# A change to a kernel

A Trainium2 kernel in raw Bass. Each change is traced through the code before it is run; then its result is given, and at the end why.

## The inputs

From the reference program:

~~~python
kernel_name = 'mk_vit_tower_d1_tok_img1024_r4_d382f7'
~~~

The reference program's inputs, by name, type and shape:

~~~text
x: float32 [16, 3, 96, 96]
L0_tok_W: float32 [256, 768]
L0_tok_b: float32 [256]
L0_attn_ln1_w: float32 [256]
L0_attn_ln1_b: float32 [256]
L0_attn_ln2_w: float32 [256]
L0_attn_ln2_b: float32 [256]
L0_attn_att_tmk: float32 [1, 1, 256]
L0_attn_att_tmv: float32 [1, 1, 256]
L0_attn_att_tmr: float32 [1, 1, 256]
L0_attn_time_decay: float32 [256]
L0_attn_time_first: float32 [256]
L0_attn_Wk: float32 [256, 256]
L0_attn_Wv: float32 [256, 256]
L0_attn_Wr: float32 [256, 256]
L0_attn_Wo: float32 [256, 256]
L0_attn_ffn_tmk: float32 [1, 1, 256]
L0_attn_ffn_tmr: float32 [1, 1, 256]
L0_attn_Wkey: float32 [1024, 256]
L0_attn_Wrec: float32 [256, 256]
L0_attn_Wval: float32 [256, 1024]
L0_ffn_w_gate: float32 [768, 256]
L0_ffn_w_up: float32 [768, 256]
L0_ffn_w_down: float32 [256, 768]
~~~

## The kernel

This version passes the check below. Parts that the changes do not touch are left out, as marked.

~~~python
import concourse.bass as bass
from concourse import mybir
from contextlib import ExitStack
P = 128
D = 256
FB = D // P
IMGS, TOK = 16, 36
NT = IMGS * TOK
PATCH = 3 * 16 * 16
PK = PATCH // P
WARM = 12
WARM2, WARM3 = 6, 10
WARM4, WARM5 = 8, 14
PIECES = 3
CH = 2
CI = IMGS // CH
CT = NT // CH
TP = TOK + 1
PW = CI * TP
HK = 1024 // P
FF = 768
FK = FF // P
QB = 32
NQB = FF * D // P // QB
LN_EPS = 1e-5
NEG = -1e38
RND = 1.5 * 2.0 ** 23
WTOP = 1024.0
QMAX = 32767.0
TINY = 1e-12
VECS = ["L0_tok_b", "L0_attn_ln1_w", "L0_attn_ln1_b", "L0_attn_ln2_w", "L0_attn_ln2_b", "L0_attn_att_tmk",
        "L0_attn_att_tmv", "L0_attn_att_tmr", "L0_attn_time_decay", "L0_attn_time_first", "L0_attn_ffn_tmk",
        "L0_attn_ffn_tmr"]
def build(nc, patches_d, vecs_d, wtok_d, wk_d, wv_d, wr_d, wo_d, wrec_d, wkey_d, wval_d, wgate_d, wup_d,
# ... lines 35 to 37 left out
    ALU = mybir.AluOpType
    ACT = mybir.ActivationFunctionType
    AX = mybir.AxisListType
    ctx = ExitStack()
    with ctx:
        def sb(name, *shape, dtype=fp32):
            return ctx.enter_context(nc.sbuf_tensor(name, list(shape), dtype))
        def sem(name):
            return ctx.enter_context(nc.semaphore(name))
        front = sb("front", P, PK * (NT + D))
        patches = front[:, 0:PK * NT].rearrange("p (c k t) -> p c k t", c=CH, k=PK)
        wtok = front[:, PK * NT:PK * (NT + D)].rearrange("p (k n) -> p k n", k=PK)
# ... lines 50 to 59 left out
        tok_b, ln1_w, ln1_b, ln2_w, ln2_b, tmk, tmv, tmr, decay, first, ftmk, ftmr = (
            vecs[:, i, :] for i in range(len(VECS)))
# ... lines 62 to 73 left out
        dev = sb("dev", P, FB, NT)
# ... lines 75 to 77 left out
        hn = sb("hn", P, FB, IMGS, TP)
        dm = sb("dm", P, FB, NT)
        xk, xv, xr = (sb(n, P, FB, NT) for n in ("xk", "xv", "xr"))
        PT = FB * IMGS * TP
        arena = sb("arena", P, 12 * PT)
        def padded(i, n=1):
            return arena[:, i * PT:(i + n) * PT].rearrange("p (b i t) -> p b i t", i=IMGS, t=TP)
# ... lines 85 to 90 left out
        def plain(i):
            return arena[:, i * PT:i * PT + FB * NT].rearrange("p (b t) -> p b t", t=NT)
# ... lines 93 to 96 left out
        tmp = sb("tmp", P, FB, NT)
        def big(i):
            return arena[:, i * FK * NT:(i + 1) * FK * NT].rearrange("p (k t) -> p k t", t=NT)
        gate, up, sig = big(0), big(1), big(2)
        def half(t, n, dtype):
            w = FK * NT // 2
            return t[:, n * w:(n + 1) * w].bitcast(dtype).rearrange("p (k t) -> p k t", t=NT)
# ... lines 104 to 118 left out
        ps = ctx.enter_context(nc.psum_tensor("ps", [P, 8, 512], fp32))
# ... lines 120 to 122 left out
        dma = {n: sem(n) for n in names}
# ... lines 124 to 129 left out
        (tok_done, mean_done, var_done, k_done, v_done, r_done, o_done, rec_done, key_done, val_done) = (
            sem(n) for n in ("tok_done", "mean_done", "var_done", "k_done", "v_done", "r_done", "o_done",
                             "rec_done", "key_done", "val_done"))
        gate_done, up_done, down_done = sem("gate_done"), sem("up_done"), sem("down_done")
        h_ready, dev_ready, sq_ready, ln_ready, rstd_ready = (
            sem(n) for n in ("h_ready", "dev_ready", "sq_ready", "ln_ready", "rstd_ready"))
        norm_ready, x0_ready, hn_ready, dm_ready, mix_ready = (
            sem(n) for n in ("norm_ready", "x0_ready", "hn_ready", "dm_ready", "mix_ready"))
        kp_ready, v_ready, z_ready, abs_ready, ea_ready = (
            sem(n) for n in ("kp_ready", "v_ready", "z_ready", "abs_ready", "ea_ready"))
# ... lines 140 to 158 left out
        tq_ready, uq_ready, prod_ready, oq_ready, ohi_ready, olo_ready, out_sc_ready, out_ready = (
            sem(n) for n in ("tq_ready", "uq_ready", "prod_ready", "oq_ready", "ohi_ready", "olo_ready",
                             "out_sc_ready", "out_ready"))
        def cols(t, c):
            return t[:, :, c * CT:(c + 1) * CT]
        def imgs(t, c, b=None):
            t = cols(t, c) if b is None else t[:, b, c * CT:(c + 1) * CT]
            return t.rearrange("p b (i t) -> p b i t" if b is None else "p (i t) -> p i t", t=TOK)
        def now(t, c, b=None):
            s = slice(c * CI, (c + 1) * CI)
            return t[:, :, s, 1:TP] if b is None else t[:, b, s, 1:TP]
        def before(t, c, b=None):
            s = slice(c * CI, (c + 1) * CI)
            return t[:, :, s, 0:TOK] if b is None else t[:, b, s, 0:TOK]
        def run(t, c, b):
            return t[:, b, c * CI:(c + 1) * CI, :].rearrange("p i t -> p (i t)")
        def bank(n, count=1):
            return ps[:, n, 0:CT] if count == 1 else ps[:, n:n + count, 0:CT]
        def bank_imgs(n):
            return ps[:, n:n + 2, 0:CT].rearrange("p b (i t) -> p b i t", t=TOK)
        def twice(ap):
            return ap.unsqueeze(1).to_broadcast([P, FB, CT])
        TOKB, MEAN1, VAR1 = (0, 2), (4, 5), (6, 7)
        KB, VB, RB = (0, 6), (2, 0), (4, 2)
        WTB = (0, 1, 0, 1, 0, 1, 0, 1, 2)
        OB, MEAN2, VAR2, RECB, KEYB, VALB = (6, 0), (2, 0), (3, 1), (4, 0), (2, 3), (6, 4)
        MEAN3, VAR3 = (6, 2), (7, 3)
        MEAN, VAR = (MEAN1, MEAN2, MEAN3), (VAR1, VAR2, VAR3)
        MXT, TOPB = 6, 7
        block = ctx.enter_context(nc.Block())
        @block.sync
        def _(sp):
            for j in range(PIECES):
                s = slice(j * PK // PIECES, (j + 1) * PK // PIECES)
                sp.dma_start(wtok[:, s, :], wtok_d[:, s, :]).then_inc(dma["in_wtok%d" % j], 16)
                sp.dma_start(patches[:, 0, s, :], patches_d[:, 0, s, :]).then_inc(dma["in_patch0_%d" % j], 16)
            sp.dma_start(patches[:, 1, :, :], patches_d[:, 1, :, :]).then_inc(dma["in_patch1"], 16)
            sp.dma_start(wk[:, :, :], wk_d).then_inc(dma["in_wk"], 16)
            sp.dma_start(wv[:, :, :], wv_d).then_inc(dma["in_wv"], 16)
            sp.dma_start(wr[:, :, :], wr_d).then_inc(dma["in_wr"], 16)
            sp.dma_start(wo[:, :, :], wo_d).then_inc(dma["in_wo"], 16)
            sp.dma_start(wrec[:, :, :], wrec_d).then_inc(dma["in_wrec"], 16)
            sp.dma_start(wkey[:, :, :], wkey_d).then_inc(dma["in_wkey"], 16)
            sp.dma_start(wval[:, :, :], wval_d).then_inc(dma["in_wval"], 16)
            for i, w in enumerate((wgate_d, wup_d, wdown_d)):
                sp.dma_start(ffn_raw[:, i, :], w).then_inc(dma["in_ffn%d" % i], 16)
            for c in range(CH):
                for m in range(FB):
                    sp.wait_ge(out_ready, FB * c + m + 1)
                    sp.dma_start(out_d[:, m, c * CT:(c + 1) * CT], x0[:, m, c * CT:(c + 1) * CT])\
                        .then_inc(dma["stored"], 16)
            sp.wait_ge(dma["stored"], 16 * CH * FB)
        @block.gpsimd
        def _(pool):
# ... lines 213 to 218 left out
            pool.affine_select(out=ident[:, :], in_=ident[:, :], compare_op=ALU.not_equal, fill=1.0, base=0,
                               pattern=[[-1, P]], channel_multiplier=1).then_inc(ident_ready, 1)
            pool.memset(hn[:, :, :, 0:1], 0.0).then_inc(const_ready, 1)
            pool.memset(kp[:, :, :, 0:1], NEG).then_inc(const_ready, 1)
            for j in (0, 1):
# ... lines 224 to 226 left out
            def divide(i):
                w3 = ffn_raw[:, i, :].rearrange("p (n q) -> p n q", q=QB)
                pool.wait_ge(binv_ready, i + 1)
                pool.tensor_tensor(w3, w3, binv[:, i, :].unsqueeze(2).to_broadcast([P, NQB, QB]),
                                   ALU.mult).then_inc(wdiv_ready, 1)
            def rescale(i):
                w3 = ffn_raw[:, i, :].rearrange("p (n q) -> p n q", q=QB)
                pool.wait_ge(wround_ready, i + 1)
                pool.wait_ge(brel_ready, i + 1)
                pool.tensor_tensor(w3, w3, bmax[:, i, :].unsqueeze(2).to_broadcast([P, NQB, QB]),
                                   ALU.mult).then_inc(wq_ready, 1)
            def bonus(c):
                pool.wait_ge(exp23_ready, c + 1)
                pool.wait_ge(v_ready, c + 1)
                pool.tensor_tensor(imgs(tmp, c), now(ex[3], c), imgs(v, c), ALU.mult).then_inc(n2_ready, 1)
            def outer_norm(c):
                pool.wait_ge(rstd_ready, c + 1)
                pool.tensor_tensor(cols(x0, c), cols(dev, c), twice(lnr[:, c, 0, :]), ALU.mult)\
                    .then_inc(x0_ready, 1)
            def bring(c):
                pool.wait_ge(exp01_ready, c + 1)
                pool.wait_ge(v_ready, c + 1)
                pool.tensor_tensor(now(ev, c), now(ex[1], c), imgs(v, c), ALU.mult).then_inc(ev_ready, 1)
            def numerator(c):
                pool.wait_ge(n2_ready, c + 1)
                pool.wait_ge(part_ready, 2 * c + 2)
                pool.tensor_tensor(cols(num, c), cols(num, c), cols(tmp, c), ALU.add).then_inc(num_ready, 1)
# ... lines 254 to 261 left out
            def hx(c):
                pool.wait_ge(x1_ready, c + 1)
                pool.tensor_tensor(cols(h, c), cols(h, c), cols(x0, c), ALU.add).then_inc(hx_ready, 1)
            def squares(c):
                for m in range(HK):
                    pool.wait_ge(relu_ready, HK * c + m + 1)
                    t = hidden[:, m, c * CT:(c + 1) * CT]
                    pool.tensor_tensor(t, t, t, ALU.mult).then_inc(hid_ready, 1)
            hx(0)
            divide(0)
# ... lines 272 to 284 left out
        def _(act):
            act.dma_start(vecs[:, :, :], vecs_d).then_inc(dma["in_vecs"], 16)
            act.preload_act_table_set("natural_log_exp_and_others")
            act.wait_ge(dma["in_vecs"], 16)
            act.activation(wneg[:, :], decay, ACT.Exp).then_inc(wneg_ready, 1)
            act.wait_ge(const_ready, 4)
            def embed(c, b):
                act.wait_ge(tok_done, FB * c + b + 1)
                act.activation(h[:, b, c * CT:(c + 1) * CT], bank(TOKB[c] + b), ACT.Identity,
                               bias=tok_b[:, b:b + 1]).then_inc(h_ready, 1)
            def square(n, c):
                act.wait_ge(dev_ready, CH * n + c + 1)
                act.activation(cols(sq, c), cols(dev, c), ACT.Square).then_inc(sq_ready, 1)
            def rstd(n, c):
                act.wait_ge(var_done, CH * n + c + 1)
                t = lnr[:, c, 0, :]
                act.activation(t, bank(VAR[n][c]), ACT.Ln, bias=eps1[:, :]).then_inc(ln_ready, 1)
                if n == 0:
                    act.activation(lnr[:, c, 1, :], bank(VAR[n][c]), ACT.Ln, bias=eps2[:, :],
                                   scale=1.0 + LN_EPS).then_inc(ln_ready, 1)
                    t = lnr[:, c, :, :]
                    act.wait_ge(ln_ready, 2 * (c + 1))
                else:
                    act.wait_ge(ln_ready, 2 * CH + CH * (n - 1) + c + 1)
                act.activation(t, t, ACT.Exp, scale=-0.5).then_inc(rstd_ready, 1)
            def affine(n, c):
                act.wait_ge(norm_ready, CH * n + c + 1)
                for b in range(FB):
                    w, o = ((ln1_w, ln1_b), (ln2_w, ln2_b))[n]
                    act.activation(now(hn, c, b), imgs(tmp if n == 0 else dev, c, b), ACT.Identity, bias=o[:, b:b + 1],
                                   scale=w[:, b:b + 1]).then_inc(hn_ready, 1)
            def key_out(c):
                act.wait_ge(k_done, c + 1)
                act.activation(now(kp, c), bank_imgs(KB[c]), ACT.Copy).then_inc(kp_ready, 1)
            def value_out(c):
                act.wait_ge(v_done, c + 1)
                act.activation(cols(v, c), bank(VB[c], 2), ACT.Copy).then_inc(v_ready, 1)
            def receptance_out(c):
                act.wait_ge(r_done, c + 1)
                act.activation(cols(z, c), bank(RB[c], 2), ACT.Copy).then_inc(z_ready, 1)
                act.activation(cols(ea, c), bank(RB[c], 2), ACT.Abs).then_inc(abs_ready, 1)
                act.wait_ge(abs_ready, c + 1)
                act.activation(cols(ea, c), cols(ea, c), ACT.Exp, scale=-1.0).then_inc(ea_ready, 1)
            def exps01(c):
                act.wait_ge(arg01_ready, c + 1)
                act.activation(now(ex01, c), now(ex01, c), ACT.Exp).then_inc(exp01_ready, 1)
            def exps23(c):
                act.wait_ge(diff_ready, FB * (c + 1))
                act.activation(now(ex[2], c), now(ex[3], c), ACT.Relu).then_inc(arg2_ready, 1)
                act.wait_ge(arg2_ready, c + 1)
                act.activation(now(ex[3], c), now(ex[3], c), ACT.Relu, scale=-1.0).then_inc(arg3_ready, 1)
                act.wait_ge(arg3_ready, c + 1)
                act.activation(now(ex23, c), now(ex23, c), ACT.Exp, scale=-1.0).then_inc(exp23_ready, 1)
            def lnden(c):
                act.wait_ge(scaled_ready, c + 1)
                act.activation(cols(den, c), cols(den, c), ACT.Ln).then_inc(lnden_ready, 1)
            def quot(c):
                act.wait_ge(logq_ready, c + 1)
                act.activation(cols(den, c), cols(den, c), ACT.Exp).then_inc(quot_ready, 1)
            def weights_out(g0, g1):
                flat = ffn_hi[:, :, :].rearrange("p a b -> p (a b)")
                for g in range(g0, g1):
                    act.wait_ge(wt_done, g + 1)
                    act.activation(flat[:, g * 512:(g + 1) * 512], ps[:, WTB[g], :], ACT.Copy)\
                        .then_inc(wt_hi_ready, 1)
            def soft(c):
                act.wait_ge(rec_done, c + 1)
                act.wait_ge(logq_ready, c + 1)
                act.wait_ge(scaled_ready, c + 1)
                act.activation(cols(z, c), bank(RECB[c], 2), ACT.Copy).then_inc(z_ready, 1)
                act.activation(cols(ea, c), bank(RECB[c], 2), ACT.Abs).then_inc(abs_ready, 1)
                act.wait_ge(abs_ready, CH + c + 1)
                act.activation(cols(ea, c), cols(ea, c), ACT.Exp, scale=-1.0).then_inc(ea_ready, 1)
                act.wait_ge(ea_ready, CH + c + 1)
                act.activation(cols(ea, c), cols(ea, c), ACT.Ln, bias=1.0).then_inc(soft_ready, 1)
            def recsig(c):
                act.wait_ge(logsig_ready, c + 1)
                act.activation(cols(ea, c), cols(ea, c), ACT.Exp).then_inc(recsig_ready, 1)
            def relu(c, m):
                act.wait_ge(key_done, HK * c + m + 1)
                if c == 0 and m == 0:
                    act.wait_ge(tok_done, FB * CH)
                act.activation(hidden[:, m, c * CT:(c + 1) * CT], bank(KEYB[m % 2]), ACT.Relu)\
                    .then_inc(relu_ready, 1)
            embed(0, 0)
            embed(0, 1)
            square(0, 0)
            embed(1, 0)
            rstd(0, 0)
            affine(0, 0)
            embed(1, 1)
            square(0, 1)
            key_out(0)
            rstd(0, 1)
            value_out(0)
            exps01(0)
            affine(0, 1)
            exps23(0)
            receptance_out(0)
            key_out(1)
            lnden(0)
            quot(0)
            value_out(1)
            receptance_out(1)
            exps01(1)
            exps23(1)
            square(1, 0)
            rstd(1, 0)
            lnden(1)
            affine(1, 0)
            quot(1)
            soft(0)
            for m in range(4):
                relu(0, m)
            square(1, 1)
            recsig(0)
            relu(0, 4)
            relu(0, 5)
            rstd(1, 1)
            relu(0, 6)
            affine(1, 1)
            relu(0, 7)
            soft(1)
            relu(1, 0)
            recsig(1)
            for m in range(1, 4):
                relu(1, m)
            square(2, 0)
            for m in range(4, 6):
                relu(1, m)
            rstd(2, 0)
            for m in range(6, HK):
                relu(1, m)
# ... lines 418 to 423 left out
            def evacuate(dst, i, done, ready, m):
                for c in range(CH):
                    act.wait_ge(done, CH * m + c + 1)
                    act.activation(dst[:, m, c * CT:(c + 1) * CT], bank((CH * m + c) % 6), ACT.Copy,
                                   scale=wrow[:, i, m:m + 1]).then_inc(ready, 1)
            def to_int(dst, src, i, m, ready):
                act.activation(dst[:, m, :], src[:, m, :], ACT.Copy, scale=fac[:, i:i + 1]).then_inc(ready, 1)
            act.wait_ge(wrow_ready, 3 * 2)
            for m in range(FK):
# ... lines 433 to 451 left out
        def _(dve):
            def round_weights(i):
                dve.wait_ge(dma["in_ffn%d" % i], 16)
                w3 = ffn_raw[:, i, :].rearrange("p (n q) -> p n q", q=QB)
                dve.tensor_reduce(bmax[:, i, :], w3, AX.X, ALU.max, apply_absolute_value=True)\
                    .then_inc(bmax_ready, 1)
                dve.wait_ge(bmax_ready, i + 1)
                dve.tensor_scalar(bmax[:, i, :], bmax[:, i, :], 1.0 / 7.0, TINY, ALU.mult, ALU.max)\
                    .then_inc(bscale_ready, 1)
                dve.wait_ge(bscale_ready, i + 1)
                dve.reciprocal(binv[:, i, :], bmax[:, i, :]).then_inc(binv_ready, 1)
            def row_scales(i):
                blocks = FK if i < 2 else FB
                s3 = bmax[:, i, :].rearrange("p (m n) -> p m n", m=blocks)
                dve.tensor_reduce(wrow[:, i, 0:blocks], s3, AX.X, ALU.max).then_inc(wrow_ready, 1)
                dve.wait_ge(wrow_ready, 2 * i + 1)
                dve.reciprocal(wrinv[:, i, 0:blocks], wrow[:, i, 0:blocks]).then_inc(wrinv_ready, 1)
                dve.wait_ge(wrinv_ready, i + 1)
                dve.scalar_tensor_tensor(s3, s3, WTOP, wrinv[:, i, 0:blocks].unsqueeze(2)
                                         .to_broadcast([P, blocks, NQB // blocks]), ALU.mult, ALU.mult)\
                    .then_inc(brel_ready, 1)
                dve.tensor_scalar(wrow[:, i, 0:blocks], wrow[:, i, 0:blocks], 1.0 / WTOP, None, ALU.mult)\
                    .then_inc(wrow_ready, 1)
            def weights_low(g0, g1):
                flat, low = (t[:, :, :].rearrange("p a b -> p (a b)") for t in (ffn_hi, ffn_lo))
                for g in range(g0, g1):
                    s = slice(g * 512, (g + 1) * 512)
                    dve.wait_ge(wt_hi_ready, g + 1)
                    dve.tensor_tensor(low[:, s], ps[:, WTB[g], :], flat[:, s], ALU.subtract)\
                        .then_inc(wt_lo_ready, 1)
            def round_weights2(i):
                dve.wait_ge(wdiv_ready, i + 1)
                dve.tensor_scalar(ffn_raw[:, i, :], ffn_raw[:, i, :], RND, RND, ALU.add, ALU.subtract)\
                    .then_inc(wround_ready, 1)
            def deviation(n, c):
                src = x0 if n == 1 else h
                dve.wait_ge(mean_done, CH * n + c + 1)
                dve.tensor_tensor(cols(dev, c), cols(src, c), twice(bank(MEAN[n][c])), ALU.subtract)\
                    .then_inc(dev_ready, 1)
            def normalise(n, c):
                dve.wait_ge(rstd_ready, CH * n + c + 1)
                dst = tmp if n == 0 else dev
                dve.tensor_tensor(cols(dst, c), cols(dev, c), twice(lnr[:, c, 1 if n == 0 else 0, :]), ALU.mult)\
                    .then_inc(norm_ready, 1)
            def shift(n, c):
                dve.wait_ge(hn_ready, FB * (CH * n + c + 1))
                if n == 1:
                    dve.wait_ge(rw_ready, c + 1)
                dve.tensor_tensor(imgs(dm, c), now(hn, c), before(hn, c), ALU.subtract).then_inc(dm_ready, 1)
            def mix(n, c, j):
                dve.wait_ge(dm_ready, CH * n + c + 1)
                dst, m = (((xk, tmk), (xv, tmv), (xr, tmr)) if n == 0 else ((xr, ftmr), (xk, ftmk)))[j]
                for b in range(FB):
                    dve.scalar_tensor_tensor(imgs(dst, c, b), imgs(dm, c, b), m[:, b:b + 1],
                                             before(hn, c, b), ALU.mult, ALU.add).then_inc(mix_ready, 1)
            def maxima(c):
                dve.wait_ge(kp_ready, c + 1)
                for b in range(FB):
                    dve.tensor_tensor_scan(run(pp, c, b), wseg[:, b, :, :].rearrange("p i t -> p (i t)"),
                                           run(kp, c, b), NEG, ALU.add, ALU.max).then_inc(pp_ready, 1)
            def exponents(c):
                dve.wait_ge(pp_ready, FB * (c + 1))
                for b in range(FB):
                    dve.scalar_tensor_tensor(now(ex[0], c, b), before(pp, c, b), wneg[:, b:b + 1],
                                             now(pp, c, b), ALU.add, ALU.subtract)
                dve.tensor_tensor(now(ex[1], c), now(kp, c), now(pp, c), ALU.subtract).then_inc(arg01_ready, 1)
            def bonus_exponents(c):
                for b in range(FB):
                    dve.scalar_tensor_tensor(now(ex[3], c, b), now(kp, c, b), first[:, b:b + 1],
                                             before(pp, c, b), ALU.add, ALU.subtract).then_inc(diff_ready, 1)
            def weight_state(c):
                dve.wait_ge(exp01_ready, c + 1)
                for b in range(FB):
                    dve.tensor_tensor_scan(run(bb, c, b), run(ex[0], c, b), run(ex[1], c, b), 0.0,
                                           ALU.mult, ALU.add).then_inc(state_ready, 1)
            def value_state(c):
                dve.wait_ge(ev_ready, c + 1)
                for b in range(FB):
                    dve.tensor_tensor_scan(run(aa, c, b), run(ex[0], c, b), run(ev, c, b), 0.0,
                                           ALU.mult, ALU.add).then_inc(state_ready, 1)
            def fraction(c):
                dve.wait_ge(exp23_ready, c + 1)
                dve.wait_ge(state_ready, 2 * FB * (c + 1))
                dve.tensor_tensor(imgs(den, c), now(ex[2], c), before(bb, c), ALU.mult).then_inc(part_ready, 1)
                dve.tensor_tensor(imgs(num, c), now(ex[2], c), before(aa, c), ALU.mult).then_inc(part_ready, 1)
                dve.wait_ge(part_ready, 2 * c + 1)
                dve.tensor_tensor(imgs(den, c), imgs(den, c), now(ex[3], c), ALU.add).then_inc(frac_ready, 1)
                dve.wait_ge(frac_ready, c + 1)
                dve.wait_ge(ea_ready, c + 1)
                dve.scalar_tensor_tensor(cols(den, c), cols(ea, c), 1.0, cols(den, c), ALU.add, ALU.mult)\
                    .then_inc(scaled_ready, 1)
            def logq(c):
                dve.wait_ge(lnden_ready, c + 1)
                dve.scalar_tensor_tensor(cols(den, c), cols(z, c), 0.0, cols(den, c), ALU.min, ALU.subtract)\
                    .then_inc(logq_ready, 1)
            def rwkv(c):
                dve.wait_ge(quot_ready, c + 1)
                dve.wait_ge(num_ready, c + 1)
                dve.tensor_tensor(cols(xk, c), cols(num, c), cols(den, c), ALU.mult).then_inc(rw_ready, 1)
            def residual(c):
                dve.wait_ge(o_done, c + 1)
                dve.tensor_tensor(cols(x0, c), cols(x0, c), bank(OB[c], 2), ALU.add).then_inc(x1_ready, 1)
            def logsig(c):
                dve.wait_ge(soft_ready, c + 1)
                dve.scalar_tensor_tensor(cols(ea, c), cols(z, c), 0.0, cols(ea, c), ALU.min, ALU.subtract)\
                    .then_inc(logsig_ready, 1)
            def channel_out(c):
                dve.wait_ge(recsig_ready, c + 1)
                dve.wait_ge(hx_ready, c + 1)
                s = slice(c * CT, (c + 1) * CT)
                for b in range(FB):
                    dve.wait_ge(val_done, FB * c + b + 1)
                    dve.tensor_tensor(xv[:, b, s], ea[:, b, s], bank(VALB[c] + b), ALU.mult)\
                        .then_inc(gated_ready, 1)
                    dve.wait_ge(gated_ready, FB * c + b + 1)
                    dve.tensor_tensor(h[:, b, s], h[:, b, s], xv[:, b, s], ALU.add).then_inc(h2_ready, 1)
            dve.wait_ge(wneg_ready, 1)
            dve.tensor_scalar(wneg[:, :], wneg[:, :], -1.0, None, ALU.mult).then_inc(wneg_ready, 1)
            dve.wait_ge(wneg_ready, 2)
            dve.memset(wseg[:, :, :, 1:TP], 0.0).then_inc(wseg_ready, 1)
            dve.wait_ge(wseg_ready, 1)
            for b in range(FB):
                dve.tensor_scalar(wseg[:, b, :, 1:TP], wseg[:, b, :, 1:TP], wneg[:, b:b + 1], None, ALU.add)\
                    .then_inc(wseg_ready, 1)
            dve.wait_ge(wseg_ready, 1 + FB)
            deviation(0, 0)
            normalise(0, 0)
            dve.wait_ge(const_ready, 10)
            shift(0, 0)
            mix(0, 0, 0)
            deviation(0, 1)
            mix(0, 0, 1)
            mix(0, 0, 2)
            maxima(0)
            exponents(0)
            bonus_exponents(0)
            normalise(0, 1)
            weight_state(0)
            shift(0, 1)
            mix(0, 1, 0)
            value_state(0)
            mix(0, 1, 1)
            mix(0, 1, 2)
            fraction(0)
            maxima(1)
            logq(0)
            exponents(1)
            rwkv(0)
            bonus_exponents(1)
            weight_state(1)
            residual(0)
            value_state(1)
            deviation(1, 0)
            fraction(1)
            normalise(1, 0)
            logq(1)
            shift(1, 0)
            mix(1, 0, 0)
            mix(1, 0, 1)
            rwkv(1)
            round_weights(0)
            logsig(0)
            round_weights(1)
            row_scales(0)
            residual(1)
            round_weights2(0)
            deviation(1, 1)
            row_scales(1)
            round_weights2(1)
            normalise(1, 1)
            shift(1, 1)
            mix(1, 1, 0)
            mix(1, 1, 1)
            round_weights(2)
            row_scales(2)
            round_weights2(2)
            channel_out(0)
            logsig(1)
            deviation(2, 0)
            normalise(2, 0)
            dve.wait_ge(norm_ready, 2 * CH + 1)
            dve.tensor_reduce(mx[:, 0, 0:1], cols(dev, 0), AX.XY, ALU.max, apply_absolute_value=True)\
                .then_inc(mx_ready, 1)
# ... lines 635 to 638 left out
            normalise(2, 1)
            dve.wait_ge(norm_ready, 2 * CH + 2)
            dve.tensor_reduce(mx[:, 0, 1:2], cols(dev, 1), AX.XY, ALU.max, apply_absolute_value=True)\
                .then_inc(mx_ready, 1)
            def reduce_max(i, count, ready, seen):
                dve.wait_ge(ready, seen)
                dve.tensor_reduce(mx1[:, i:i + 1], mx[:, i, 0:count], AX.X, ALU.max).then_inc(mx1_ready, 1)
            def core_max(i):
                dve.wait_ge(mxt_done, i + 1)
                dve.tensor_reduce(top[0:1, i:i + 1], ps[0:1, MXT, 0:P], AX.X, ALU.max).then_inc(top_ready, 1)
            steps = [0]
            def small(ins):
                steps[0] += 1
                ins.then_inc(scale_step, 1)
                dve.wait_ge(scale_step, steps[0])
            def scale(i, one):
                dve.wait_ge(topb_done, i + 1)
                if one is None:
                    small(dve.tensor_scalar(sc[:, i:i + 1], ps[:, TOPB, 0:1], 1.0 / QMAX, TINY, ALU.mult, ALU.max))
                    dve.reciprocal(fac[:, i:i + 1], sc[:, i:i + 1]).then_inc(scale_ready, 1)
                    return
                small(dve.tensor_scalar(sc[:, i:i + 1], ps[:, TOPB, 0:1], one[1], TINY, ALU.mult, ALU.max))
                small(dve.reciprocal(isc[:, i:i + 1], sc[:, i:i + 1]))
                dve.tensor_scalar(fac[:, i:i + 1], isc[:, i:i + 1], one[0], None, ALU.mult).then_inc(scale_ready, 1)
            def worth(i, a, b):
                small(dve.tensor_scalar(raw[:, i:i + 1], a, b, None, ALU.mult))
                small(dve.tensor_scalar(unit[:, i:i + 1], raw[:, i:i + 1], 1.0 / QMAX, None, ALU.mult))
                return raw[:, i:i + 1], unit[:, i:i + 1]
# ... lines 667 to 671 left out
            for c in range(CH):
                dve.tensor_scalar(cols(x_q, c), cols(dev, c), fac[:, 0:1], None, ALU.mult).then_inc(xq_ready, 1)
                dve.wait_ge(xq_ready, c + 1)
                dve.tensor_copy(cols(x_hi, c), cols(x_q, c)).then_inc(xhi_ready, 1)
                dve.wait_ge(xhi_ready, c + 1)
                dve.tensor_tensor(cols(x_lo, c), cols(x_q, c), cols(x_hi, c), ALU.subtract).then_inc(xlo_ready, 1)
            for m in range(FK):
                dve.wait_ge(gate_ready, CH * (m + 1))
# ... lines 680 to 710 left out
            for m in range(FK + 1):
                if m < FK:
                    dve.wait_ge(uq_ready, m + 1)
                    dve.wait_ge(tq_ready, m + 1)
                    dve.tensor_tensor(up[:, m, :], silu_q[:, m, :], up_q[:, m, :], ALU.mult).then_inc(prod_ready, 1)
                if m == 0:
                    by_prod = worth(4, sc[:, 2:3], sc[:, 3:4])
# ... lines 718 to 725 left out
            scale(4, by_prod)
            dve.tensor_scalar(out_sc[:, :], wrow[:, 2, 0:FB], sc[:, 4:5], None, ALU.mult).then_inc(out_sc_ready, 1)
            weights_low(8, 9)
            for m in range(FK):
# ... lines 730 to 735 left out
            for c in range(CH):
                for m in range(FB):
                    dve.wait_ge(down_done, FB * c + m + 1)
                    s = slice(c * CT, (c + 1) * CT)
                    dve.scalar_tensor_tensor(x0[:, m, s], bank(FB * c + m), out_sc[:, m:m + 1], h[:, m, s],
                                             ALU.mult, ALU.add).then_inc(out_ready, 1)
        @block.tensor
        def _(pe):
            def product(dst, w, src, m, c, blocks, rhs=None):
                for k in range(blocks):
                    r = src[:, k, c * CT:(c + 1) * CT] if rhs is None else rhs(k)
                    last = pe.matmul(dst, w[:, k, m * P:(m + 1) * P], r, start=(k == 0), stop=(k == blocks - 1))
                return last
            def embed(c, m):
                for k in range(PK):
                    if c == 0 and m == 0 and k * PIECES % PK == 0:
                        pe.wait_ge(dma["in_wtok%d" % (k * PIECES // PK)], 16)
                        pe.wait_ge(dma["in_patch0_%d" % (k * PIECES // PK)], 16)
                    if c == 1 and m == 0 and k == 0:
                        pe.wait_ge(dma["in_patch1"], 16)
                    last = pe.matmul(bank(TOKB[c] + m), wtok[:, k, m * P:(m + 1) * P], patches[:, c, k, :],
                                     start=(k == 0), stop=(k == PK - 1))
                last.then_inc(tok_done, 1)
            def spread(dst, src, c):
                for k in range(FB):
                    last = pe.matmul(dst, mean_w[:, :], src[:, k, c * CT:(c + 1) * CT], start=(k == 0),
                                     stop=(k == FB - 1))
                return last
            def project(w, src, banks, done, c):
                for m in range(FB):
                    last = product(bank(banks[c] + m), w, src, m, c, FB)
                last.then_inc(done, 1)
            def key_head(c):
                if c == 0:
                    pe.wait_ge(dma["in_wk"], 16)
                    pe.wait_ge(h_ready, FB * CH)
                else:
                    pe.wait_ge(ln_ready, 2 * CH)
                pe.wait_ge(mix_ready, 3 * FB * c + FB)
                project(wk, xk, KB, k_done, c)
            def value_head(c):
                if c == 0:
                    pe.wait_ge(dma["in_wv"], 16)
                else:
                    pe.wait_ge(kp_ready, 1)
                pe.wait_ge(mix_ready, 3 * FB * c + 2 * FB)
                project(wv, xv, VB, v_done, c)
            def receptance_head(c):
                if c == 0:
                    pe.wait_ge(dma["in_wr"], 16)
                    pe.wait_ge(dev_ready, CH)
                else:
                    pe.wait_ge(v_ready, 1)
                pe.wait_ge(mix_ready, 3 * FB * (c + 1))
                project(wr, xr, RB, r_done, c)
            def weights(g0, g1):
                for g in range(g0, g1):
                    i = g // 3
                    pe.wait_ge(wq_ready, i + 1)
                    if g == 0:
                        pe.wait_ge(ident_ready, 1)
                        pe.wait_ge(z_ready, 2 * CH)
                        pe.wait_ge(abs_ready, 2 * CH)
                    if 2 <= g < 8:
                        pe.wait_ge(wt_lo_ready, g - 1)
                    kb, mb = (FB, FK) if i < 2 else (FK, FB)
                    for j in range(4):
                        k, m = divmod(4 * (g % 3) + j, mb)
                        last = pe.transpose(ps[:, WTB[g], j * P:(j + 1) * P],
                                            ffn_raw[:, i, (m * kb + k) * P:(m * kb + k + 1) * P], ident[:, :])
                    last.then_inc(wt_done, 1)
            def wkv_out(c):
                if c == 0:
                    pe.wait_ge(dma["in_wo"], 16)
                pe.wait_ge(kp_ready, CH)
                pe.wait_ge(v_ready, CH)
                pe.wait_ge(rw_ready, c + 1)
                project(wo, xk, OB, o_done, c)
            def warm(count, b):
                for _ in range(count):
                    pe.matmul(ps[:, b, 0:P], mean_w[:, :], mean_w[:, :], start=True, stop=True)
            def mean1(c):
                pe.wait_ge(h_ready, FB * (c + 1))
                spread(bank(MEAN1[c]), h, c).then_inc(mean_done, 1)
            def var1(c):
                pe.wait_ge(sq_ready, c + 1)
                spread(bank(VAR1[c]), sq, c).then_inc(var_done, 1)
            pe.wait_ge(const_ready, 1)
            warm(WARM, 7)
            embed(0, 0)
            embed(0, 1)
            mean1(0)
            embed(1, 0)
            var1(0)
            embed(1, 1)
            mean1(1)
            key_head(0)
            var1(1)
            value_head(0)
            receptance_head(0)
            key_head(1)
            value_head(1)
            receptance_head(1)
            def mean2(c):
                pe.wait_ge(x1_ready, c + 1)
                if c == 0:
                    pe.wait_ge(z_ready, CH)
                    pe.wait_ge(abs_ready, CH)
                spread(bank(MEAN2[c]), x0, c).then_inc(mean_done, 1)
            def var2(c):
                pe.wait_ge(sq_ready, CH + c + 1)
                spread(bank(VAR2[c]), sq, c).then_inc(var_done, 1)
            def receptance(c):
                if c == 0:
                    pe.wait_ge(dma["in_wrec"], 16)
                    pe.wait_ge(z_ready, 1)
                    pe.wait_ge(abs_ready, 1)
                else:
                    pe.wait_ge(dev_ready, CH + 2)
                    pe.wait_ge(ln_ready, 3 * CH)
                pe.wait_ge(mix_ready, 3 * FB * CH + 2 * FB * c + FB)
                project(wrec, xr, RECB, rec_done, c)
            def keys(c, m0, m1):
                if (c, m0) == (0, 0):
                    pe.wait_ge(dma["in_wkey"], 16)
                    pe.wait_ge(dev_ready, CH + 1)
                    pe.wait_ge(ln_ready, 2 * CH + 1)
                pe.wait_ge(mix_ready, 3 * FB * CH + 2 * FB * (c + 1))
                for m in range(m0, m1):
                    n = HK * c + m
                    if n >= 2:
                        pe.wait_ge(relu_ready, n - 1)
                    product(bank(KEYB[m % 2]), wkey, xk, m, c, FB).then_inc(key_done, 1)
            def values(c):
                if c == 0:
                    pe.wait_ge(dma["in_wval"], 16)
                else:
                    pe.wait_ge(z_ready, CH + 1)
                    pe.wait_ge(abs_ready, CH + 1)
                for m in range(FB):
                    for k in range(HK):
                        if m == 0:
                            pe.wait_ge(hid_ready, HK * c + k + 1)
                        last = pe.matmul(bank(VALB[c] + m), wval[:, k, m * P:(m + 1) * P],
                                         hidden[:, k, c * CT:(c + 1) * CT], start=(k == 0), stop=(k == HK - 1))
                    last.then_inc(val_done, 1)
            def mean3(c):
                pe.wait_ge(h2_ready, FB * (c + 1))
                if c == 1:
                    pe.wait_ge(relu_ready, HK * CH)
                spread(bank(MEAN3[c]), h, c).then_inc(mean_done, 1)
            def var3(c):
                pe.wait_ge(sq_ready, 2 * CH + c + 1)
                spread(bank(VAR3[c]), sq, c).then_inc(var_done, 1)
            wkv_out(0)
            pe.wait_ge(z_ready, 1)
            pe.wait_ge(abs_ready, 1)
            warm(WARM2, 5)
            mean2(0)
            warm(WARM2, 5)
            var2(0)
            warm(WARM3, 5)
            receptance(0)
            keys(0, 0, 2)
            wkv_out(1)
            keys(0, 2, 4)
            mean2(1)
            keys(0, 4, 6)
            var2(1)
            keys(0, 6, HK)
            values(0)
            receptance(1)
            keys(1, 0, 4)
            mean3(0)
# ... lines 910 to 918 left out
            def spread_max(i):
                pe.wait_ge(mx1_ready, i + 1)
                if i == 0:
                    pe.wait_ge(dev_ready, 3 * CH)
                    pe.wait_ge(ln_ready, 4 * CH)
                    pe.wait_ge(const_ready, 2)
                else:
                    pe.wait_ge(scale_ready, i)
                pe.transpose(ps[0:1, MXT, 0:P], mx1[:, i:i + 1], ident[:, :]).then_inc(mxt_done, 1)
                pe.wait_ge(top_ready, i + 1)
                pe.matmul(ps[:, TOPB, 0:1], ones_row[0:1, :], top[0:1, i:i + 1], start=True, stop=True)\
                    .then_inc(topb_done, 1)
            def split_product(dst, w, hi, lo, k, m, c, start, stop):
                ws, cs = slice(m * P, (m + 1) * P), slice(c * CT, (c + 1) * CT)
                pe.matmul(dst, w[0][:, k, ws], hi[:, k, cs], start=start, stop=False)
                pe.matmul(dst, w[0][:, k, ws], lo[:, k, cs], start=False, stop=False)
                return pe.matmul(dst, w[1][:, k, ws], hi[:, k, cs], start=False, stop=stop)
            def expand(w, done, ready, before_ready):
                for m in range(FK):
                    for c in range(CH):
# ... lines 939 to 945 left out
                        for k in range(FB):
                            last = split_product(bank(n % 6), w, x_hi, x_lo, k, m, c, k == 0, k == FB - 1)
                        last.then_inc(done, 1)
            spread_max(0)
            warm(WARM4, 5)
# ... lines 951 to 970 left out
def kernel(**inputs):
# ... lines 972 to 974 left out
    def inner(w):
        return w.reshape(-1, P, w.shape[1]).transpose(1, 0, 2)
    def outer(w):
        return w.reshape(-1, P, w.shape[1]).transpose(1, 0, 2).reshape(P, -1)
# ... lines 979 to 992 left out
    for name, a in arrays.items():
        feeds[name + "_dram"] = np.ascontiguousarray(a)
        args.append(nc.dram_tensor(name + "_dram", a.shape, mybir.dt.float32, kind="ExternalInput").ap())
    out = nc.dram_tensor("out_dram", (P, FB, NT), mybir.dt.float32, kind="ExternalOutput").ap()
# ... lines 997 to 1001 left out
~~~

## The check

Each version is built for the chip and then run in the instruction-level simulator with its race detector on. The run must end, and the outputs must be finite and agree with the reference within bounds. A version can fail by a data race, a semaphore race, a deadlock, NaN or inf, wrong values, a read of memory that it has not written, or a refusal by the build. The simulator fills memory that was never written with NaN and refuses most reads of bytes that still belong to an earlier tile.

## Change 1, to the kernel above

~~~diff
--- before.py
+++ after.py
@@ -8,8 +8,8 @@
 NT = IMGS * TOK
 PATCH = 3 * 16 * 16
 PK = PATCH // P
-WARM = 12
-WARM2, WARM3 = 6, 10
+WARM = 5
+WARM2 = 10
 WARM4, WARM5 = 8, 14
 PIECES = 3
 CH = 2
@@ -181,7 +181,7 @@
         TOKB, MEAN1, VAR1 = (0, 2), (4, 5), (6, 7)
         KB, VB, RB = (0, 6), (2, 0), (4, 2)
         WTB = (0, 1, 0, 1, 0, 1, 0, 1, 2)
-        OB, MEAN2, VAR2, RECB, KEYB, VALB = (6, 0), (2, 0), (3, 1), (4, 0), (2, 3), (6, 4)
+        OB, MEAN2, VAR2, RECB, KEYB, VALB = (4, 0), (6, 0), (7, 1), (4, 0), (2, 3), (6, 4)
         MEAN3, VAR3 = (6, 2), (7, 3)
         MEAN, VAR = (MEAN1, MEAN2, MEAN3), (VAR1, VAR2, VAR3)
         MXT, TOPB = 6, 7
@@ -307,12 +307,6 @@
                 else:
                     act.wait_ge(ln_ready, 2 * CH + CH * (n - 1) + c + 1)
                 act.activation(t, t, ACT.Exp, scale=-0.5).then_inc(rstd_ready, 1)
-            def affine(n, c):
-                act.wait_ge(norm_ready, CH * n + c + 1)
-                for b in range(FB):
-                    w, o = ((ln1_w, ln1_b), (ln2_w, ln2_b))[n]
-                    act.activation(now(hn, c, b), imgs(tmp if n == 0 else dev, c, b), ACT.Identity, bias=o[:, b:b + 1],
-                                   scale=w[:, b:b + 1]).then_inc(hn_ready, 1)
             def key_out(c):
                 act.wait_ge(k_done, c + 1)
                 act.activation(now(kp, c), bank_imgs(KB[c]), ACT.Copy).then_inc(kp_ready, 1)
@@ -321,10 +315,10 @@
                 act.activation(cols(v, c), bank(VB[c], 2), ACT.Copy).then_inc(v_ready, 1)
             def receptance_out(c):
                 act.wait_ge(r_done, c + 1)
-                act.activation(cols(z, c), bank(RB[c], 2), ACT.Copy).then_inc(z_ready, 1)
                 act.activation(cols(ea, c), bank(RB[c], 2), ACT.Abs).then_inc(abs_ready, 1)
                 act.wait_ge(abs_ready, c + 1)
                 act.activation(cols(ea, c), cols(ea, c), ACT.Exp, scale=-1.0).then_inc(ea_ready, 1)
+                act.activation(cols(z, c), bank(RB[c], 2), ACT.Copy).then_inc(z_ready, 1)
             def exps01(c):
                 act.wait_ge(arg01_ready, c + 1)
                 act.activation(now(ex01, c), now(ex01, c), ACT.Exp).then_inc(exp01_ready, 1)
@@ -371,27 +365,24 @@
             square(0, 0)
             embed(1, 0)
             rstd(0, 0)
-            affine(0, 0)
             embed(1, 1)
             square(0, 1)
             key_out(0)
             rstd(0, 1)
             value_out(0)
             exps01(0)
-            affine(0, 1)
             exps23(0)
             receptance_out(0)
             key_out(1)
             lnden(0)
             quot(0)
             value_out(1)
+            exps01(1)
             receptance_out(1)
-            exps01(1)
             exps23(1)
             square(1, 0)
             rstd(1, 0)
             lnden(1)
-            affine(1, 0)
             quot(1)
             soft(0)
             for m in range(4):
@@ -402,7 +393,6 @@
             relu(0, 5)
             rstd(1, 1)
             relu(0, 6)
-            affine(1, 1)
             relu(0, 7)
             soft(1)
             relu(1, 0)
@@ -493,6 +483,12 @@
                 dst = tmp if n == 0 else dev
                 dve.tensor_tensor(cols(dst, c), cols(dev, c), twice(lnr[:, c, 1 if n == 0 else 0, :]), ALU.mult)\
                     .then_inc(norm_ready, 1)
+            def affine(n, c):
+                dve.wait_ge(norm_ready, CH * n + c + 1)
+                for b in range(FB):
+                    w, o = ((ln1_w, ln1_b), (ln2_w, ln2_b))[n]
+                    dve.tensor_scalar(now(hn, c, b), imgs(tmp if n == 0 else dev, c, b), w[:, b:b + 1], o[:, b:b + 1],
+                                      ALU.mult, ALU.add).then_inc(hn_ready, 1)
             def shift(n, c):
                 dve.wait_ge(hn_ready, FB * (CH * n + c + 1))
                 if n == 1:
@@ -542,6 +538,7 @@
                     .then_inc(scaled_ready, 1)
             def logq(c):
                 dve.wait_ge(lnden_ready, c + 1)
+                dve.wait_ge(z_ready, c + 1)
                 dve.scalar_tensor_tensor(cols(den, c), cols(z, c), 0.0, cols(den, c), ALU.min, ALU.subtract)\
                     .then_inc(logq_ready, 1)
             def rwkv(c):
@@ -577,6 +574,7 @@
             deviation(0, 0)
             normalise(0, 0)
             dve.wait_ge(const_ready, 10)
+            affine(0, 0)
             shift(0, 0)
             mix(0, 0, 0)
             deviation(0, 1)
@@ -587,27 +585,29 @@
             bonus_exponents(0)
             normalise(0, 1)
             weight_state(0)
+            affine(0, 1)
+            value_state(0)
+            fraction(0)
             shift(0, 1)
+            logq(0)
             mix(0, 1, 0)
-            value_state(0)
+            rwkv(0)
             mix(0, 1, 1)
             mix(0, 1, 2)
-            fraction(0)
             maxima(1)
-            logq(0)
             exponents(1)
-            rwkv(0)
+            residual(0)
             bonus_exponents(1)
+            deviation(1, 0)
             weight_state(1)
-            residual(0)
             value_state(1)
-            deviation(1, 0)
             fraction(1)
             normalise(1, 0)
-            logq(1)
+            affine(1, 0)
             shift(1, 0)
             mix(1, 0, 0)
             mix(1, 0, 1)
+            logq(1)
             rwkv(1)
             round_weights(0)
             logsig(0)
@@ -619,6 +619,7 @@
             row_scales(1)
             round_weights2(1)
             normalise(1, 1)
+            affine(1, 1)
             shift(1, 1)
             mix(1, 1, 0)
             mix(1, 1, 1)
@@ -746,16 +747,24 @@
                     r = src[:, k, c * CT:(c + 1) * CT] if rhs is None else rhs(k)
                     last = pe.matmul(dst, w[:, k, m * P:(m + 1) * P], r, start=(k == 0), stop=(k == blocks - 1))
                 return last
-            def embed(c, m):
+            def embed_first():
                 for k in range(PK):
-                    if c == 0 and m == 0 and k * PIECES % PK == 0:
+                    if k * PIECES % PK == 0:
                         pe.wait_ge(dma["in_wtok%d" % (k * PIECES // PK)], 16)
                         pe.wait_ge(dma["in_patch0_%d" % (k * PIECES // PK)], 16)
-                    if c == 1 and m == 0 and k == 0:
-                        pe.wait_ge(dma["in_patch1"], 16)
+                    for m in range(FB):
+                        last = pe.matmul(bank(TOKB[0] + m), wtok[:, k, m * P:(m + 1) * P], patches[:, 0, k, :],
+                                         start=(k == 0), stop=(k == PK - 1))
+                        if k == PK - 1:
+                            last.then_inc(tok_done, 1)
+            def embed(c, m, k0, k1):
+                if (c, m, k0) == (1, 0, 0):
+                    pe.wait_ge(dma["in_patch1"], 16)
+                for k in range(k0, k1):
                     last = pe.matmul(bank(TOKB[c] + m), wtok[:, k, m * P:(m + 1) * P], patches[:, c, k, :],
                                      start=(k == 0), stop=(k == PK - 1))
-                last.then_inc(tok_done, 1)
+                if k1 == PK:
+                    last.then_inc(tok_done, 1)
             def spread(dst, src, c):
                 for k in range(FB):
                     last = pe.matmul(dst, mean_w[:, :], src[:, k, c * CT:(c + 1) * CT], start=(k == 0),
@@ -807,8 +816,10 @@
             def wkv_out(c):
                 if c == 0:
                     pe.wait_ge(dma["in_wo"], 16)
-                pe.wait_ge(kp_ready, CH)
-                pe.wait_ge(v_ready, CH)
+                    pe.wait_ge(z_ready, 1)
+                    pe.wait_ge(abs_ready, 1)
+                else:
+                    pe.wait_ge(v_ready, CH)
                 pe.wait_ge(rw_ready, c + 1)
                 project(wo, xk, OB, o_done, c)
             def warm(count, b):
@@ -822,25 +833,24 @@
                 spread(bank(VAR1[c]), sq, c).then_inc(var_done, 1)
             pe.wait_ge(const_ready, 1)
             warm(WARM, 7)
-            embed(0, 0)
-            embed(0, 1)
+            embed_first()
             mean1(0)
-            embed(1, 0)
+            embed(1, 0, 0, 4)
             var1(0)
-            embed(1, 1)
+            embed(1, 0, 4, PK)
+            embed(1, 1, 0, PK)
             mean1(1)
             key_head(0)
             var1(1)
             value_head(0)
             receptance_head(0)
             key_head(1)
+            wkv_out(0)
             value_head(1)
-            receptance_head(1)
             def mean2(c):
                 pe.wait_ge(x1_ready, c + 1)
                 if c == 0:
-                    pe.wait_ge(z_ready, CH)
-                    pe.wait_ge(abs_ready, CH)
+                    pe.wait_ge(kp_ready, CH)
                 spread(bank(MEAN2[c]), x0, c).then_inc(mean_done, 1)
             def var2(c):
                 pe.wait_ge(sq_ready, CH + c + 1)
@@ -848,8 +858,6 @@
             def receptance(c):
                 if c == 0:
                     pe.wait_ge(dma["in_wrec"], 16)
-                    pe.wait_ge(z_ready, 1)
-                    pe.wait_ge(abs_ready, 1)
                 else:
                     pe.wait_ge(dev_ready, CH + 2)
                     pe.wait_ge(ln_ready, 3 * CH)
@@ -858,8 +866,8 @@
             def keys(c, m0, m1):
                 if (c, m0) == (0, 0):
                     pe.wait_ge(dma["in_wkey"], 16)
-                    pe.wait_ge(dev_ready, CH + 1)
-                    pe.wait_ge(ln_ready, 2 * CH + 1)
+                    pe.wait_ge(z_ready, CH)
+                    pe.wait_ge(abs_ready, CH)
                 pe.wait_ge(mix_ready, 3 * FB * CH + 2 * FB * (c + 1))
                 for m in range(m0, m1):
                     n = HK * c + m
@@ -869,6 +877,8 @@
             def values(c):
                 if c == 0:
                     pe.wait_ge(dma["in_wval"], 16)
+                    pe.wait_ge(dev_ready, CH + 1)
+                    pe.wait_ge(ln_ready, 2 * CH + 1)
                 else:
                     pe.wait_ge(z_ready, CH + 1)
                     pe.wait_ge(abs_ready, CH + 1)
@@ -887,14 +897,11 @@
             def var3(c):
                 pe.wait_ge(sq_ready, 2 * CH + c + 1)
                 spread(bank(VAR3[c]), sq, c).then_inc(var_done, 1)
-            wkv_out(0)
-            pe.wait_ge(z_ready, 1)
-            pe.wait_ge(abs_ready, 1)
-            warm(WARM2, 5)
             mean2(0)
-            warm(WARM2, 5)
+            receptance_head(1)
             var2(0)
-            warm(WARM3, 5)
+            pe.wait_ge(v_ready, CH)
+            warm(WARM2, 1)
             receptance(0)
             keys(0, 0, 2)
             wkv_out(1)
~~~

### Trace

1. Hunks in order.
   - Constants: WARM becomes 5, WARM2 becomes 10, WARM3 goes.
   - Banks: OB[0] moves 6,7 to 4,5; MEAN2[0] moves 2 to 6; VAR2[0] moves 3 to 7.
   - ACT: `affine` and its four calls go. `receptance_out` now copies z after the `ea` Exp. `exps01(1)` precedes `receptance_out(1)`.
   - DVE: `affine` arrives as `tensor_scalar` on hn, signalling hn_ready. `logq` gains a z_ready wait. The chunk 0 and chunk 1 calls are reordered, with `logq(0)` and `rwkv(0)` around `mix(0, 1, 0)`.
   - PE: `embed_first` interleaves banks 0 and 1; `embed` takes k0, k1. `wkv_out` waits change, and `wkv_out(0)` precedes `value_head(1)`. `receptance_head(1)` follows `mean2(0)`. Waits move among `mean2`, `receptance`, `keys` and `values`. The tail warms go, leaving `warm(WARM2, 1)`.

2. Does the split embedding lose a wait or a count? PK=6 and PIECES=3, so `k * PIECES % PK == 0` holds at k=0,2,4 and names pieces 0,1,2. Banks 0 and 1 each have one open group. The Trainium skill limits a `first_mm` clear to its own bank, so m=1 does not disturb m=0. tok_done reaches 1 and 2 at k=5. `embed(1, 0, 0, 4)` waits for in_patch1 and adds nothing. var1(0) uses bank 6 while bank 2 is open. k=4,5 continue with start False, and tok_done becomes 3. embed(1,1) makes it 4. Values unchanged.

3. Can the opening stall? mean1(0) needs h_ready 2, from ACT embed(0,0) and (0,1). var1(0) needs sq_ready 1, and square(0,0) stands before ACT embed(1,0), which needs tok_done 3. rstd(0,0) gets var_done 1. ACT embed(1,1) then brings h_ready to 4 for mean1(1). This part moves.

4. Is the new DVE affine legal and ordered? Source tmp, output hn and the two `[P, 1]` fp32 scalars w and o are all in SBUF. vecs was loaded by DMA; ACT waits for in_vecs before it raises wneg_ready, and DVE waits for that. The norm_ready wait covers normalise, shift waits hn_ready 2, and `const_ready, 10` precedes affine(0,0). Pool `bonus(0)` overwrites tmp chunk 0 only after exp23_ready 1, which depends on diff_ready from DVE instructions behind the hn_ready wait. Nothing open here.

5. Early banks.
   - key_head(0), banks 0,1: h_ready 4 covers the embedding reads.
   - value_head(0), banks 2,3: the same wait.
   - receptance_head(0), banks 4,5: dev_ready 2 covers the mean reads.
   - key_head(1), banks 6,7: ln_ready 4 covers the variance reads.
   - wkv_out(0), banks 4,5: z_ready 1 and abs_ready 1 cover both readers in receptance_out(0).
   Each is closed by its wait.

6. Do the reordered queues still make progress around chunk 1? ACT after exps01(0): `exps23(0)`, `receptance_out(0)`, `key_out(1)`, `lnden(0)`, `quot(0)`. DVE after weight_state(0): `affine(0, 1)`, `value_state(0)`, `fraction(0)`, `shift(0, 1)`, `logq(0)`, `mix(0, 1, 0)`.
   fraction(0) needs exp23_ready 1, state_ready 4, ea_ready 1 and part_ready, all from chunk 0 work: ACT exps23(0) and receptance_out(0), with Pool `bring(0)` feeding value_state(0). For receptance_out(0), r_done 1 needs mix_ready 6, which mix(0,0,2) supplied. So scaled_ready reaches 1. affine(0,1) had norm_ready 2, from var_done 2 through rstd(0,1), which stands before value_out(0). shift(0,1) then gives dm_ready 2.

7. logq(0) waits `lnden_ready, c + 1` = 1. The first increment is in ACT `lnden(0)`, queued behind `key_out(1)`. That begins `act.wait_ge(k_done, c + 1)` = 2. k_done gets 1 from key_head(0); its second increment comes from key_head(1).
   key_head(1) waits `mix_ready, 3 * FB * c + FB` = 3·2·1+2 = 8. Chunk 0 mixes gave three calls of two increments, so 6. Numbers 7 and 8 come from `mix(0, 1, 0)`, which DVE issues only after `logq(0)`.

8. Could anything break that ring? Does lnden(0) issue earlier on ACT? The edited call list leaves `key_out(1)` above `lnden(0)`. Does another instruction raise mix_ready? Only `mix` does among the printed definitions, and later mix calls stand behind logq(0) too. Could ACT pass its blocked key_out(1)? The Trainium skill gives ScalarE and VectorE strict FIFO queues. The old DVE order ran mix(0,1,0), mix(0,1,1), mix(0,1,2) before logq(0), so mix_ready 8 arrived first and k_done 2 followed. The ring is new: DVE logq(0) → ACT lnden(0) → ACT key_out(1) → PE key_head(1) → DVE mix(0,1,0) → DVE logq(0).

9. The remaining places, briefly.
   - z: moved behind the Exp, but logq now waits z_ready c+1, so z is written before its read.
   - wkv_out(1), banks 0,1: v_ready 2 covers value_out(1).
   - mean2(0), bank 6: kp_ready 2 covers key_out(1), and var2(0) in bank 7 follows it.
   - values(0), banks 6,7: dev_ready 3 and ln_ready 5 cover MEAN2 and VAR2 reads.
   - keys(0,0), banks 2,3: z_ready 2 and abs_ready 2 cover receptance_out(1).
   - warm in bank 1: follows v_ready 2.
   - Left-out expand and kernel lines concern later or host work and decide nothing here.

10. Weighing: the accesses reached before the stall are ordered by the waits in steps 2 to 5. The cycle in steps 7 and 8 does not depend on timing and closes during time mixing, before any output is stored. The forecast is that ACT, PE and DVE stop on k_done 2, mix_ready 8 and lnden_ready 1, and the run never ends.

Verdict before the run: it deadlocks (chance of passing: 2 in 100).

### Result

The version deadlocked.

~~~text
DeadlockException: Deadlock detected!
simulate(): machine quiescent with 33 timeline(s) still parked — deadlock:
  core 0 I-109: parked on SemWait { wait: SyncWait { sync_type: semaphore, id: 169, ant_name: Some("exp01_ready"), wait_mode: sem_ge_imm, wait_value: Some(2), wait_reg: None }, receive_overhead_ns: 8 }
  core 0 I-227: parked on SemWait { wait: SyncWait { sync_type: semaphore, id: 139, ant_name: Some("k_done"), wait_mode: sem_ge_imm, wait_value: Some(2), wait_reg: None }, receive_overhead_ns: 8 }
  core 0 I-501: parked on SemWait { wait: SyncWait { sync_type: semaphore, id: 178, ant_name: Some("lnden_ready"), wait_mode: sem_ge_imm, wait_value: Some(1), wait_reg: None }, receive_overhead_ns: 11 }
[cut]
~~~

## Trying a fix

Steps 7 and 8 found it: of the printed waits, k_done 2 is `key_out(1)` and lnden_ready 1 is `logq(0)`; exp01_ready 2, likely `bring(1)`, follows. The rest is cut. Moving `lnden(0)` and `quot(0)` before `key_out(1)` breaks the ring and keeps the early `logq(0)`.

~~~diff
--- before.py
+++ after.py
@@ -374,7 +374,7 @@
             exps23(0)
             receptance_out(0)
-            key_out(1)
             lnden(0)
             quot(0)
+            key_out(1)
             value_out(1)
             exps01(1)
~~~

`lnden(0)` and `quot(0)` need only chunk 0 work: scaled_ready 1 from `fraction(0)` and logq_ready 1 from `logq(0)`. DVE then reaches `mix(0, 1, 0)`, mix_ready 8 frees `key_head(1)`, and `key_out(1)` follows; no count changes. The main risk is the left-out Pool order: `rwkv(0)` now precedes `maxima(1)`, so `numerator(0)` must stand before `bring(1)`. A hidden race among the moved bank waits is also possible, but the printed readers are covered. Chance of passing: 82 in 100.

The patched version passed the check.

The run confirms that the ring is gone and that no fault it hid fails the check; the patched version was not run on a chip. This is a cure: `key_out(1)` waits its turn and DVE keeps its early `logq(0)`. Moving `lnden(0)` alone ahead of `key_out(1)` would have broken this ring; moving `quot(0)` ahead as well was not needed for that. The Pool calls are left out, so the forecast could not check their order, and `bring(1)` as the owner of the `exp01_ready` wait is inferred. The pass implies that `numerator(0)` stands before `bring(1)`, because the opposite order would close another ring through `rwkv(0)` and `exponents(1)`.

## Why change 1 failed

The rule is that a wait holds everything behind it on its queue, so an increment must not stand behind a wait that depends on it. The Trainium skill gives strict FIFO queues for ScalarE and VectorE. Before the change, `mix(0, 1, 0)` stood ahead of `logq(0)`, so `key_out(1)` could precede `lnden(0)` safely. The semaphore counts do not depend on timing. A chip would hang too, though that was not run.

The trace in hindsight. The forecast was right, and steps 7 and 8 decided it. The patched version supports the bank and z orderings of steps 5 and 9 in the simulator only, since those lines are unchanged by the repair. Two points rested on left-out lines: step 6 takes it that Pool issues `bring(0)`, whose call is not printed, and step 8 excludes another source of `mix_ready` only among the printed definitions. The pass agrees with the first, since `fraction(0)` had to complete.

To carry over. When instructions are reordered on one engine's queue, follow each wait through every engine's queue, in the order it has after the change, until it reaches a satisfied increment or returns to an instruction behind the first wait.
